# A change to a kernel

A Trainium2 kernel in Tile. Each change is traced through the code before it is run; then its result is given, and at the end why.

## The inputs

From the reference program:

~~~python
kernel_name = 'mk_cond_seq_d2_seqx_r2_ed7e4c'
~~~

The reference program's inputs, by name, type and shape:

~~~text
x: float32 [128, 128, 1024]
itok_B_1_2: int32 [128]
L0_cond_W_down: float32 [3, 1024, 512]
L0_cond_b_down: float32 [3, 512]
L0_cond_W_up: float32 [3, 512, 1024]
L0_cond_b_up: float32 [3, 1024]
L0_cond_gamma: float32 [3, 1024]
L0_cond_beta: float32 [3, 1024]
L1_cond_W_down: float32 [3, 1024, 512]
L1_cond_b_down: float32 [3, 512]
L1_cond_W_up: float32 [3, 512, 1024]
L1_cond_b_up: float32 [3, 1024]
L1_cond_ln_w: float32 [3, 1024]
L1_cond_ln_b: float32 [3, 1024]
~~~

## The kernel

This version passes the check below.

~~~python
import heapq
import itertools
from contextlib import ExitStack
import concourse.bass as bass
import concourse.tile as tile
from concourse import mybir
from concourse.bass import ds, ts
from concourse._compat import with_exitstack
F32 = mybir.dt.float32
I32 = mybir.dt.int32
AF = mybir.ActivationFunctionType
ALU = mybir.AluOpType
ENG = mybir.EngineType
AX = mybir.AxisListType
IN_ORDER = mybir.DependencyInfo(mybir.DependencyClass.NoSync, mybir.DependencyReason.DATA)
P = 128
SQ = 32
NQ = P // SQ
LN_EPS = 1e-05
@with_exitstack
def kernel_body(
    ctx: ExitStack,
    tc: tile.TileContext,
    x: bass.AP,
    itok: bass.AP,
    layers: list,
    out: bass.AP,
):
    nc = tc.nc
    B, S, H = x.shape
    R, _, K = layers[0][0].shape
    assert S == P and B == P and H == 2 * K and R == 3
    NPAIR = (B - R + 1) // 2
    W = H
    FIRST = ["B11", "B21", "T3", "B22", "T1", "T2", "T4"]
    ORDER = ["B11", "B21", "T2", "T1", "T3", "B22", "T4"]
    const = ctx.enter_context(tc.tile_pool(name="const", bufs=1))
    wpool = ctx.enter_context(tc.tile_pool(name="weights", bufs=1))
    work = ctx.enter_context(tc.tile_pool(name="work", bufs=2))
    small = ctx.enter_context(tc.tile_pool(name="small", bufs=3))
    psum = ctx.enter_context(tc.tile_pool(name="psum", bufs=2, space=bass.MemoryType.PSUM))
    dram = ctx.enter_context(tc.tile_pool(name="mid", bufs=1, space=bass.MemoryType.DRAM))
    NI = NPAIR + 1
    hd = [dram.tile([2, S, K], F32, tag=f"hd{n}", name=f"hd{n}") for n in range(NI)]
    mid = [dram.tile([2, S, H], F32, tag=f"mid{n}", name=f"mid{n}") for n in range(NI)]
    scratch = {
        (layer, up): {
            t: dram.tile([P, R, W], F32, tag=f"{t}_{layer}{up}", name=f"{t}_{layer}{up}")
            for t in ("T1", "T2", "T3", "T4")
        }
        for layer in range(2)
        for up in (0, 1)
    }
    def flat(tag, bufs, name, size=2048):
        return work.tile([P, size], F32, tag=tag, name=name, bufs=bufs)
    def block_rows(layer, up, name, q, r):
        w = layers[layer][2 if up else 0]
        rows, cols = w.shape[1] // NQ, w.shape[2] // 2
        k, n = int(name[1]) - 1, int(name[2]) - 1
        src = w[r, ds(q * rows + k * rows // 2, rows // 2), ts(n, cols)]
        return src.rearrange("(j i) c -> i j c", i=SQ)
    def load_block(dst, layer, up, name, roles):
        cols = layers[layer][2 if up else 0].shape[2] // 2
        for q in range(NQ):
            for k, r in enumerate(roles):
                nc.sync.dma_start(
                    dst[ts(q, SQ), k].rearrange("p (j c) -> p j c", c=cols),
                    block_rows(layer, up, name, q, r),
                )
    def weight_tile(name):
        return wpool.tile([P, R, W], F32, tag="w", name=name, bufs=8)
    def table(v, tag):
        t = wpool.tile([P, R, H], F32, tag=tag, name=tag)[:, :, 0 : v.shape[1]]
        nc.scalar.dma_start(t, v.rearrange("(o r) n -> o r n", o=1).to_broadcast((P, R, v.shape[1])))
        return t
    def bias_table(v, tag):
        n = v.shape[1] // 2
        t = table(v, tag)
        nc.vector.tensor_tensor(t[:, :, n:], t[:, :, n:], t[:, :, 0:n], ALU.subtract)
        return t
    def first_weights():
        t = {}
        for name in ("B11", "B21", "B12", "B22"):
            t[name] = weight_tile(name + "_00")
            load_block(t[name], 0, 0, name, range(R))
        return t
    def first_sums(t):
        for name in ("T1", "T2", "T4"):
            t[name] = weight_tile(name + "_00")
        for r in range(R):
            nc.vector.tensor_tensor(t["T1"][:, r], t["B12"][:, r], t["B11"][:, r], ALU.subtract)
            nc.vector.tensor_tensor(t["T2"][:, r], t["B22"][:, r], t["T1"][:, r], ALU.subtract)
        for r in range(R):
            nc.vector.tensor_tensor(t["B12"][:, r], t["B22"][:, r], t["B12"][:, r], ALU.subtract)
            nc.vector.tensor_tensor(t["T4"][:, r], t["B21"][:, r], t["T2"][:, r], ALU.subtract)
        t["T3"] = t.pop("B12")
    def load_later(layer, up, r):
        u = wpool.tile([P, 3, W], F32, tag="bu", name="sums_u")
        v = wpool.tile([P, 3, W], F32, tag="gamma", name="sums_v")
        for k, name in enumerate(("B11", "B12", "B22")):
            load_block(u[:, k : k + 1], layer, up, name, [r])
        load_block(v[:, 0:1], layer, up, "B21", [r])
        return u, v
    def later_sums(layer, up, r, u, v):
        nc.vector.tensor_tensor(v[:, 1], u[:, 1], u[:, 0], ALU.subtract)
        nc.vector.tensor_tensor(v[:, 2], u[:, 2], v[:, 1], ALU.subtract)
        nc.vector.tensor_tensor(u[:, 1], u[:, 2], u[:, 1], ALU.subtract)
        nc.vector.tensor_tensor(v[:, 0], v[:, 0], v[:, 2], ALU.subtract)
        for name, src in (("T1", v[:, 1]), ("T2", v[:, 2]), ("T3", u[:, 1]), ("T4", v[:, 0])):
            nc.sync.dma_start(scratch[layer, up][name][:, r], src)
    def load_weight(t, layer, up, name):
        t[name] = weight_tile(f"{name}_{layer}{up}")
        if name[0] == "B":
            load_block(t[name], layer, up, name, range(R))
        else:
            nc.sync.dma_start(t[name], scratch[layer, up][name])
    area = flat("s", 3, "sorting", 1792)
    used = [0]
    def f32(shape, name):
        n = 1
        for k in shape[1:]:
            n *= k
        piece = area[:, used[0] : used[0] + n]
        used[0] += n
        assert used[0] <= 1152
        if len(shape) == 3:
            piece = piece.rearrange("p (a b) -> p a b", b=shape[2])
        return piece
    def clamped(raw, shape, name):
        low = f32(shape, name)
        nc.vector.tensor_scalar(low, raw, float(-R), float(R - 1), ALU.max, ALU.min)
        wrap = f32(shape, name)
        nc.vector.tensor_scalar(wrap, low, 0.0, float(R), ALU.is_lt, ALU.mult)
        nc.vector.tensor_tensor(low, low, wrap, ALU.add)
        return low
    raw_row = const.tile([P, B], I32, name="raw_row")
    nc.sync.dma_start(raw_row, itok.rearrange("(o b) -> o b", o=1).to_broadcast((P, B)))
    raw_col = const.tile([P, 1], I32, name="raw_col")
    nc.sync.dma_start(raw_col, itok.rearrange("(b o) -> b o", o=1))
    weights = first_weights()
    iota_i = const.tile([P, B], I32, name="iota_i")
    nc.gpsimd.iota(iota_i, [[1, B]], base=0, channel_multiplier=0)
    iota_c = const.tile([P, 1], I32, name="iota_c")
    nc.gpsimd.iota(iota_c, [[0, 1]], base=0, channel_multiplier=1)
    iota_row, iota_col = f32([P, B], "iota_row"), f32([P, 1], "iota_col")
    nc.vector.tensor_copy(iota_row, iota_i)
    nc.vector.tensor_copy(iota_col, iota_c)
    mhalf = const.tile([P, 2], F32, name="mhalf")
    nc.vector.memset(mhalf, -0.5)
    eps = const.tile([P, 1], F32, name="eps")
    nc.vector.memset(eps, LN_EPS)
    role_row = clamped(raw_row, [P, B], "role_row")
    role_col = clamped(raw_col, [P, 1], "role_col")
    eq, lower = f32([P, B], "eq"), f32([P, B], "lower")
    nc.vector.tensor_scalar(eq, role_row, role_col, None, ALU.is_equal)
    nc.vector.tensor_scalar(lower, iota_row, iota_col, None, ALU.is_lt)
    nc.vector.tensor_tensor(lower, lower, eq, ALU.mult)
    rank = f32([P, 1], "rank")
    nc.vector.tensor_reduce(rank, lower, AX.X, ALU.add)
    count = f32([P, R], "count")
    hit = f32([P, B], "hit")
    for r in range(R):
        nc.vector.tensor_scalar(hit, role_row, float(r), None, ALU.is_equal)
        nc.vector.tensor_reduce(count[:, r : r + 1], hit, AX.X, ALU.add)
    count_i = const.tile([P, R], I32, name="count_i")
    nc.vector.tensor_copy(count_i, count)
    odd_i = const.tile([P, R], I32, name="odd_i")
    nc.vector.tensor_scalar(odd_i, count_i, 1, None, ALU.bitwise_and)
    odd, even = f32([P, R], "odd"), f32([P, R], "even")
    nc.vector.tensor_copy(odd, odd_i)
    nc.vector.tensor_tensor(even, count, odd, ALU.subtract)
    own = f32([P, 3], "own")
    nc.vector.memset(own, 0.0)
    pref = f32([P, R, 3], "pref")
    nc.vector.memset(pref, 0.0)
    sel = f32([P, R], "sel")
    for r in range(R):
        nc.vector.tensor_copy(pref[:, r, 0:1], even[:, r : r + 1])
        if r:
            nc.vector.tensor_tensor(
                pref[:, r, 1:2], pref[:, r - 1, 1:2], even[:, r - 1 : r], ALU.add
            )
            nc.vector.tensor_tensor(
                pref[:, r, 2:3], pref[:, r - 1, 2:3], odd[:, r - 1 : r], ALU.add
            )
        nc.vector.tensor_scalar(sel[:, r : r + 1], role_col, float(r), None, ALU.is_equal)
        nc.vector.scalar_tensor_tensor(
            own, pref[:, r], sel[:, r : r + 1], own, ALU.mult, ALU.add
        )
    slot, left, move = f32([P, 1], "slot"), f32([P, 1], "left"), f32([P, 1], "move")
    nc.vector.tensor_tensor(slot, own[:, 1:2], rank, ALU.add)
    nc.vector.tensor_tensor(left, rank, own[:, 0:1], ALU.is_ge)
    nc.vector.scalar_tensor_tensor(
        move, own[:, 2:3], float(B - R + 1), slot, ALU.add, ALU.subtract
    )
    nc.vector.scalar_tensor_tensor(slot, move, left, slot, ALU.mult, ALU.add)
    onehot = f32([P, B], "onehot")
    nc.vector.tensor_scalar(onehot, iota_row, slot, None, ALU.is_equal)
    def gathered(col, name):
        wide = f32([P, SQ], name + "_wide")
        nc.vector.tensor_copy(wide, col.to_broadcast((P, SQ)))
        ps = psum.tile([P, 512], F32, tag="a", name=name + "_ps", bufs=2)
        nc.tensor.matmul(ps[0:SQ, 0:B], wide, onehot, start=True, stop=True)
        t = const.tile([1, B], I32, name=name)
        nc.vector.tensor_copy(t, ps[0:1, 0:B])
        return t
    zero = area[:, 1152:1792]
    nc.gpsimd.memset(zero, 0.0)
    for t in ("b", "e"):
        for k in range(3):
            ps = psum.tile([P, 512], F32, tag=t, name=f"{t}_{k}", bufs=3)
            nc.tensor.matmul(ps, zero[:, 0:P], zero[:, P:640], start=True, stop=True)
    perm = gathered(iota_col, "perm")
    role = gathered(role_col, "role")
    def reg(t, s, engines, top):
        return nc.values_load(
            t[0:1, s : s + 1],
            engines=engines,
            min_val=0,
            max_val=top,
            skip_runtime_bounds_check_because="computed on the chip, always in this range",
        )
    def roles(n, engines):
        if n < NPAIR:
            r = reg(role, 2 * n, engines, R - 1)
            return [r, r]
        return [reg(role, 2 * n + s, engines, R - 1) for s in range(2)]
    def samples(n, engine):
        return [reg(perm, 2 * n + s, [engine], B - 1) for s in range(2)]
    def quartered(t, srcs):
        for s, src in enumerate(srcs):
            n = src.shape[-1] // NQ
            for q in range(NQ):
                nc.sync.dma_start(
                    t[s][ts(q, SQ)], src[:, ts(q, n)].rearrange("(a t) c -> t a c", t=SQ)
                )
    def x_of(layer, n, engine):
        if layer:
            return [mid[n][s] for s in range(2)]
        return [x[ds(i, 1)].rearrange("o s h -> (o s) h") for i in samples(n, engine)]
    def winograd_sums(dst, a):
        half = a.shape[2] // 2
        a11, a12, a21, a22 = (a[:, i, ts(k, half)] for i in range(2) for k in range(2))
        nc.gpsimd.tensor_tensor(dst[:, 1], a11, a21, ALU.subtract)
        nc.gpsimd.tensor_tensor(a21, a21, a22, ALU.add)
        nc.gpsimd.tensor_tensor(dst[:, 0], a21, a11, ALU.subtract)
        nc.gpsimd.tensor_tensor(dst[:, 2], a12, dst[:, 0], ALU.subtract)
    def product(ps, a, w, r, cols, start=False):
        n = a.shape[1]
        for j in range(n):
            nc.tensor.matmul(
                ps[:, 0:cols],
                a[:, j],
                w[:, ds(r, 1), ts(j, cols)],
                start=start and j == 0,
                stop=j == n - 1,
                skip_group_check=True,
            )
    BANKS = {"b": 3, "a": 2, "e": 3}
    def bank(t, tag):
        return psum.tile([P, 512], F32, tag=t, name=f"{t}{tag}", bufs=BANKS[t])
    def seeded(t, tag, bias, r, cols):
        ps = bank(t, tag)
        k = "be".index(t)
        nc.scalar.copy(ps[:, 0:cols], bias[:, ds(r, 1), ts(k, cols)].rearrange("p o n -> p (o n)"))
        return ps
    def item_products(item, cols):
        n, a, w, rr, sums = item.n, item.a, item.w, item.rr, item.sums
        half = a.shape[2] // 2
        A = lambda i, k: a[:, i, ts(k, half)]
        ps = {}
        seed = lambda t, key, r: ps.update({key: seeded(t, item.tag, item.bias, r, cols)})
        if n < NPAIR:
            r = rr[0]
            def s1():
                product(ps["b"], A(0, 0), w["B11"], r, cols)
                item.begin(0, 0, ps["b"])
            def s2():
                ps["a"] = bank("a", item.tag)
                product(ps["a"], A(0, 1), w["B21"], r, cols, True)
                item.end(0, 0, ps["a"])
            def s3():
                product(ps["b"], sums[:, 0], w["T2"], r, cols)
                item.begin(0, 1, ps["b"])
            def s4():
                product(ps["e"], A(1, 0), w["T1"], r, cols)
                item.begin(1, 1, ps["e"])
            def s5():
                product(ps["b"], sums[:, 1], w["T3"], r, cols)
                item.end(1, 1, ps["b"])
            def s6():
                product(ps["e"], sums[:, 2], w["B22"], r, cols)
                item.end(0, 1, ps["e"])
            def s7():
                product(ps["b"], A(1, 1), w["T4"], r, cols)
                item.whole(1, 0, ps["b"])
            steps = [(2 * i, f) for i, f in enumerate((s1, s2, s3, s4, s5, s6, s7))]
            return steps + [(-4, lambda: seed("b", "b", r)), (1.5, lambda: seed("e", "e", r))]
        def left_over(s):
            r = rr[s]
            def t1():
                product(ps[s, "b"], A(s, 0), w["B11"], r, cols)
                item.begin(s, 1, ps[s, "b"])
                product(ps[s, "b"], A(s, 1), w["B21"], r, cols)
                item.whole(s, 0, ps[s, "b"])
            def t2():
                product(ps[s, "e"], A(s, 0), w["T1"], r, cols)
                product(ps[s, "e"], A(s, 1), w["B22"], r, cols)
                item.end(s, 1, ps[s, "e"])
            return [
                (6 * s - 4, lambda: seed("b", (s, "b"), r)),
                (6 * s - 1, lambda: seed("e", (s, "e"), r)),
                (6 * s, t1),
                (6 * s + 3, t2),
            ]
        return left_over(0) + left_over(1)
    class Down:
        LOAD, REST, PREPARE = -11.9, -11.8, -8.8
        def __init__(self, layer, n, w, tables):
            self.layer, self.n, self.w, self.bias = layer, n, w, tables[0]
            self.tag = f"d{layer}_{n}"
        def load(self):
            self.xq = [
                flat("q", 4, f"xq{self.tag}_{s}", H).rearrange("p (a c) -> p a c", a=NQ)
                for s in range(2)
            ]
            quartered(self.xq, x_of(self.layer, self.n, ENG.SP))
        def load_rest(self):
            pass
        def prepare(self):
            self.a = flat("t", 3, "xT" + self.tag).rearrange("p (s j c) -> p s j c", s=2, c=P)
            for s in range(2):
                nc.vector.transpose(
                    self.a[:, s].rearrange("p j (a t) -> p j a t", t=SQ),
                    self.xq[s].rearrange("p a (j i) -> p j a i", i=SQ),
                )
            self.sums = None
            if self.n < NPAIR:
                self.sums = flat("s", 3, "S" + self.tag, 1792)[:, 0:1536].rearrange(
                    "p (m j c) -> p m j c", m=3, c=P
                )
                winograd_sums(self.sums, self.a)
            self.rr = roles(self.n, [ENG.PE, ENG.Activation])
        def products(self):
            return [(0 if self.n < NPAIR else -0.5, self.first)] + item_products(self, K // 2)
        def first(self):
            self.h = flat("h", 2, "h" + self.tag, K * 2).rearrange("p (s n) -> p s n", s=2)
        def part(self, s, k):
            return self.h[:, s, ts(k, K // 2)]
        def begin(self, s, k, ps):
            nc.scalar.copy(self.part(s, k), ps[:, 0 : K // 2])
        def end(self, s, k, ps):
            y = self.part(s, k)
            nc.vector.tensor_tensor(y, ps[:, 0 : K // 2], y, ALU.add)
            nc.scalar.activation(y, y, AF.Gelu)
        def whole(self, s, k, ps):
            nc.scalar.activation(self.part(s, k), ps[:, 0 : K // 2], AF.Gelu)
        def finish(self):
            at = 12.5
            return [(at, lambda: nc.scalar.dma_start(hd[self.n].rearrange("s p n -> p s n"), self.h))]
    class Up:
        LOAD, REST, PREPARE = -11.5, -7, -5.5
        def __init__(self, layer, n, w, tables):
            self.layer, self.n, self.w, self.tables = layer, n, w, tables
            self.bias = tables[0]
            self.tag = f"u{layer}_{n}"
        def load(self):
            self.hq = flat("q", 4, "hq" + self.tag, H).rearrange(
                "p (s a c) -> p s a c", s=2, a=NQ
            )
            quartered([self.hq[:, s] for s in range(2)], [hd[self.n][s] for s in range(2)])
        def load_rest(self):
            self.x = flat("t", 3, "x" + self.tag).rearrange("p (s n) -> p s n", s=2)
            for s, src in enumerate(x_of(self.layer, self.n, ENG.SP)):
                nc.sync.dma_start(self.x[:, s], src)
        def prepare(self):
            both = flat("s", 3, "hT" + self.tag, 1792)
            self.a = both[:, 0:1024].rearrange("p (s j c) -> p s j c", s=2, c=P)
            for s in range(2):
                nc.vector.transpose(
                    self.a[:, s].rearrange("p j (a t) -> p j a t", t=SQ),
                    self.hq[:, s].rearrange("p a (j i) -> p j a i", i=SQ),
                )
            self.sums = None
            if self.n < NPAIR:
                self.sums = both[:, 1024:1792].rearrange("p (m j c) -> p m j c", m=3, c=P)
                winograd_sums(self.sums, self.a)
            self.rr = roles(self.n, [ENG.PE, ENG.DVE, ENG.Pool, ENG.Activation])
            self.stat = small.tile([P, 2, 2], F32, tag="stat", name="stat" + self.tag)
        def products(self):
            return item_products(self, H // 2)
        def part(self, s, k):
            return self.x[:, s, ts(k, H // 2)]
        def begin(self, s, k, ps):
            y = self.part(s, k)
            nc.vector.tensor_tensor(y, ps, y, ALU.add)
        def end(self, s, k, ps):
            y = self.part(s, k)
            nc.vector.scalar_tensor_tensor(
                y, ps, 1.0, y, ALU.mult, ALU.add, accum_out=self.stat[:, s, k : k + 1]
            )
        whole = end
        def finish(self):
            steps = []
            for s in range(2):
                t = (10.4 if self.n < NPAIR else 6 * s + 3.4) if s == 0 else 12.4
                one = lambda n: small.tile([P, 2], F32, tag=n, name=n + self.tag, bufs=6)
                box = {}
                row = lambda k, s=s: self.tables[k][:, ds(self.rr[s], 1), :].rearrange(
                    "p o n -> p (o n)"
                )
                def squares(s=s, box=box, one=one):
                    part, box["m"], box["v"] = one("part"), one("mean"), one("var")
                    nc.scalar.mul(part, self.stat[:, s], -1.0 / H)
                    m, v = box["m"][:, 0:1], box["v"][:, 0:1]
                    nc.scalar.activation(m, part[:, 0:1], AF.Identity, bias=part[:, 1:2])
                    box["o"] = flat("q", 4, f"o{self.tag}_{s}", H)
                    nc.scalar.activation(box["o"], self.x[:, s], AF.Square, bias=m, accum_out=v)
                    nc.scalar.activation(v, v, AF.Identity, bias=eps, scale=1.0 / H)
                    nc.gpsimd.tensor_tensor(v, v, mhalf[:, 0:1], ALU.pow)
                def scaled(s=s, box=box, row=row):
                    nc.vector.scalar_tensor_tensor(
                        box["o"], self.x[:, s], box["m"][:, 0:1], row(1), ALU.add, ALU.mult
                    )
                def stored(s=s, box=box, row=row):
                    o, v = box["o"], box["v"][:, 0:1]
                    if s == 0:
                        nc.scalar.mul(o, o, v)
                        nc.gpsimd.tensor_tensor(o, o, row(2), ALU.add)
                    else:
                        nc.vector.scalar_tensor_tensor(o, o, v, row(2), ALU.mult, ALU.add)
                    if self.layer == 0:
                        dst = mid[self.n][s]
                    else:
                        i = reg(perm, 2 * self.n + s, [ENG.SP], B - 1)
                        dst = out[ds(i, 1)].rearrange("o s h -> (o s) h")
                    nc.sync.dma_start(dst, o)
                steps += [(t, squares), (t + 1.3, scaled), (t + 3.1, stored)]
            return steps
    SLOTS = 7
    events = []
    count_ = itertools.count()
    def at(time, step):
        heapq.heappush(events, (time, next(count_), step))
    bd = [bias_table(layers[0][1], "beta")]
    first_sums(weights)
    state = {(0, 0): (weights, bd)}
    later = [(layer, up, r) for layer, up in ((0, 1), (1, 0), (1, 1)) for r in range(R)]
    phases = [(0, 0), (0, 1), (1, 0), (1, 1)]
    def begin(ph):
        layer, up = ph
        v = layers[layer]
        if up:
            state[ph] = ({}, [bias_table(v[3], "bu"), table(v[4], "gamma")])
        else:
            state[ph] = ({}, [bias_table(v[1], "bu")])
    def move_bias(ph):
        state[ph] = (state[ph][0], [bias_table(layers[ph[0]][1], "beta")])
    def make(ph, n, box):
        layer, up = ph
        box["item"] = (Up if up else Down)(layer, n, *state[ph])
    sequence = list(range(NPAIR // 2)) + [NPAIR] + list(range(NPAIR // 2, NPAIR))
    for k, ph in enumerate(phases):
        for m, n in enumerate(sequence):
            base = SLOTS * (k * NI + m)
            box = {}
            kind = Up if ph[1] else Down
            at(base + kind.LOAD, lambda ph=ph, n=n, box=box: (make(ph, n, box), box["item"].load()))
            at(base + kind.REST, lambda box=box: box["item"].load_rest())
            def go(box=box, base=base):
                item = box["item"]
                item.prepare()
                for time, step in item.products() + item.finish():
                    at(base + time, step)
            at(base + kind.PREPARE, go)
            if ph == (1, 0) and m == NI // 2:
                at(base, lambda: move_bias((1, 0)))
        if k + 1 < len(phases):
            nxt = phases[k + 1]
            at(base - 2 * SLOTS, lambda nxt=nxt: begin(nxt))
            if nxt[1]:
                end = base + 2 * SLOTS - 1
                at(end, lambda nxt=nxt: state[nxt][1].append(table(layers[nxt[0]][5], "beta")))
            names = FIRST if k == 0 else ORDER
            for i, name in enumerate(ORDER):
                free = 2 * ORDER.index(names[i - 1]) if i else -SLOTS
                at(base + free + 0.75, lambda nxt=nxt, name=name: load_weight(state[nxt][0], *nxt, name))
    for i, job in enumerate(later):
        uv = []
        at(SLOTS * (4 + 2 * i) + 0.25, lambda job=job, uv=uv: uv.extend(load_later(*job)))
        at(SLOTS * (5 + 2 * i) + 0.25, lambda job=job, uv=uv: later_sums(*job, *uv))
    issued = {}
    traced = nc.cur_bb.bb.instructions
    while events:
        step = heapq.heappop(events)[2]
        before = len(traced)
        step()
        for i in traced[before:]:
            if str(i.engine).split('.')[-1] not in "PE".split(): continue
            last = issued.get(i.engine)
            if last is not None:
                tc.add_manual_dep(i, last.name, IN_ORDER, reason="order of the steps")
            issued[i.engine] = i
_INS = [
    "x", "itok_B_1_2",
    "L0_cond_W_down", "L0_cond_b_down", "L0_cond_W_up", "L0_cond_b_up", "L0_cond_gamma", "L0_cond_beta",
    "L1_cond_W_down", "L1_cond_b_down", "L1_cond_W_up", "L1_cond_b_up", "L1_cond_ln_w", "L1_cond_ln_b",
]
def kernel(**inputs):
    import numpy as _np
    import concourse.bacc as _bacc
    import concourse.tile as _tile
    from concourse import mybir as _mybir
    from concourse.bass_utils import run_bass_kernel_spmd as _run
    nc = _bacc.Bacc("TRN2", target_bir_lowering=False, num_devices=1)
    arrays, args = {}, []
    for name in _INS:
        a = _np.ascontiguousarray(inputs[name])
        arrays[f"in_{name}_dram"] = a
        args.append(nc.dram_tensor(f"in_{name}_dram", a.shape, _mybir.dt.from_np(a.dtype), kind="ExternalInput").ap())
    shape = inputs["x"].shape
    out = nc.dram_tensor("out_0_dram", shape, F32, kind="ExternalOutput").ap()
    with _tile.TileContext(nc) as tc:
        kernel_body(tc, args[0], args[1], [args[2:8], args[8:14]], out)
    r = _run(nc, [arrays], core_ids=[0])
    return r.results[0]["out_0_dram"]
~~~

## The check

Each version is built for the chip and then run in the instruction-level simulator with its race detector on. The run must end, and the outputs must be finite and agree with the reference within bounds. A version can fail by a data race, a semaphore race, a deadlock, NaN or inf, wrong values, a read of memory that it has not written, or a refusal by the build. The simulator fills memory that was never written with NaN and refuses most reads of bytes that still belong to an earlier tile. Tile gives a tile its slot at its first write; tiles of one tag take their slots in the order in which the code first writes them, while other ready work may be reordered; a deadlock over slots is found when the kernel is built.

## Change 1, to the kernel above

~~~diff
--- before.py
+++ after.py
@@ -76,8 +76,9 @@
     def bias_table(v, tag):
         n = v.shape[1] // 2
         t = table(v, tag)
-        nc.vector.tensor_tensor(t[:, :, n:], t[:, :, n:], t[:, :, 0:n], ALU.subtract)
-        return t
+        def subtract():
+            nc.vector.tensor_tensor(t[:, :, n:], t[:, :, n:], t[:, :, 0:n], ALU.subtract)
+        return t, subtract
     def first_weights():
         t = {}
         for name in ("B11", "B21", "B12", "B22"):
@@ -269,7 +270,7 @@
         half = a.shape[2] // 2
         A = lambda i, k: a[:, i, ts(k, half)]
         ps = {}
-        seed = lambda t, key, r: ps.update({key: seeded(t, item.tag, item.bias, r, cols)})
+        seed = lambda t, key, r: ps.update({key: seeded(t, item.tag, item.ph.bias, r, cols)})
         if n < NPAIR:
             r = rr[0]
             def s1():
@@ -295,7 +296,7 @@
                 product(ps["b"], A(1, 1), w["T4"], r, cols)
                 item.whole(1, 0, ps["b"])
             steps = [(2 * i, f) for i, f in enumerate((s1, s2, s3, s4, s5, s6, s7))]
-            return steps + [(-4, lambda: seed("b", "b", r)), (1.5, lambda: seed("e", "e", r))]
+            return steps + [(item.SEED, lambda: seed("b", "b", r)), (1.5, lambda: seed("e", "e", r))]
         def left_over(s):
             r = rr[s]
             def t1():
@@ -308,16 +309,17 @@
                 product(ps[s, "e"], A(s, 1), w["B22"], r, cols)
                 item.end(s, 1, ps[s, "e"])
             return [
-                (6 * s - 4, lambda: seed("b", (s, "b"), r)),
+                (6 * s + item.SEED, lambda: seed("b", (s, "b"), r)),
                 (6 * s - 1, lambda: seed("e", (s, "e"), r)),
                 (6 * s, t1),
                 (6 * s + 3, t2),
             ]
         return left_over(0) + left_over(1)
     class Down:
-        LOAD, REST, PREPARE = -11.9, -11.8, -8.8
-        def __init__(self, layer, n, w, tables):
-            self.layer, self.n, self.w, self.bias = layer, n, w, tables[0]
+        LOAD, REST, PREPARE, SEED = -11.9, -11.8, -8.8, -4
+        def __init__(self, ph, n):
+            self.ph, self.layer, self.n, self.w = ph, ph.layer, n, ph.weights
+            layer = ph.layer
             self.tag = f"d{layer}_{n}"
         def load(self):
             self.xq = [
@@ -359,10 +361,10 @@
             at = 12.5
             return [(at, lambda: nc.scalar.dma_start(hd[self.n].rearrange("s p n -> p s n"), self.h))]
     class Up:
-        LOAD, REST, PREPARE = -11.5, -7, -5.5
-        def __init__(self, layer, n, w, tables):
-            self.layer, self.n, self.w, self.tables = layer, n, w, tables
-            self.bias = tables[0]
+        LOAD, REST, PREPARE, SEED = -11.5, -7, -5.5, -4
+        def __init__(self, ph, n):
+            self.ph, self.layer, self.n, self.w = ph, ph.layer, n, ph.weights
+            layer = ph.layer
             self.tag = f"u{layer}_{n}"
         def load(self):
             self.hq = flat("q", 4, "hq" + self.tag, H).rearrange(
@@ -406,7 +408,7 @@
                 t = (10.4 if self.n < NPAIR else 6 * s + 3.4) if s == 0 else 12.4
                 one = lambda n: small.tile([P, 2], F32, tag=n, name=n + self.tag, bufs=6)
                 box = {}
-                row = lambda k, s=s: self.tables[k][:, ds(self.rr[s], 1), :].rearrange(
+                row = lambda t, s=s: t[:, ds(self.rr[s], 1), :].rearrange(
                     "p o n -> p (o n)"
                 )
                 def squares(s=s, box=box, one=one):
@@ -420,15 +422,15 @@
                     nc.gpsimd.tensor_tensor(v, v, mhalf[:, 0:1], ALU.pow)
                 def scaled(s=s, box=box, row=row):
                     nc.vector.scalar_tensor_tensor(
-                        box["o"], self.x[:, s], box["m"][:, 0:1], row(1), ALU.add, ALU.mult
+                        box["o"], self.x[:, s], box["m"][:, 0:1], row(self.ph.gamma), ALU.add, ALU.mult
                     )
                 def stored(s=s, box=box, row=row):
                     o, v = box["o"], box["v"][:, 0:1]
                     if s == 0:
                         nc.scalar.mul(o, o, v)
-                        nc.gpsimd.tensor_tensor(o, o, row(2), ALU.add)
+                        nc.gpsimd.tensor_tensor(o, o, row(self.ph.beta), ALU.add)
                     else:
-                        nc.vector.scalar_tensor_tensor(o, o, v, row(2), ALU.mult, ALU.add)
+                        nc.vector.scalar_tensor_tensor(o, o, v, row(self.ph.beta), ALU.mult, ALU.add)
                     if self.layer == 0:
                         dst = mid[self.n][s]
                     else:
@@ -442,49 +444,63 @@
     count_ = itertools.count()
     def at(time, step):
         heapq.heappush(events, (time, next(count_), step))
-    bd = [bias_table(layers[0][1], "beta")]
+    class Phase:
+        def __init__(self, layer, up):
+            self.layer, self.up, self.weights = layer, up, {}
+            self.vectors = layers[layer][3:] if up else layers[layer][1:2]
+        def load_bias(self, tag):
+            self.next_bias, self.subtract = bias_table(self.vectors[0], tag)
+        def set_bias(self):
+            self.subtract()
+            self.bias = self.next_bias
+        def load_gamma(self):
+            self.gamma = table(self.vectors[1], "gamma")
+        def load_beta(self):
+            self.beta = table(self.vectors[2], "beta")
+    phases = [Phase(layer, up) for layer in range(2) for up in (0, 1)]
+    phases[0].load_bias("beta")
+    phases[0].set_bias()
+    phases[0].weights = weights
     first_sums(weights)
-    state = {(0, 0): (weights, bd)}
-    later = [(layer, up, r) for layer, up in ((0, 1), (1, 0), (1, 1)) for r in range(R)]
-    phases = [(0, 0), (0, 1), (1, 0), (1, 1)]
-    def begin(ph):
-        layer, up = ph
-        v = layers[layer]
-        if up:
-            state[ph] = ({}, [bias_table(v[3], "bu"), table(v[4], "gamma")])
-        else:
-            state[ph] = ({}, [bias_table(v[1], "bu")])
-    def move_bias(ph):
-        state[ph] = (state[ph][0], [bias_table(layers[ph[0]][1], "beta")])
-    def make(ph, n, box):
-        layer, up = ph
-        box["item"] = (Up if up else Down)(layer, n, *state[ph])
+    later = [(ph.layer, ph.up, r) for ph in phases[1:] for r in range(R)]
     sequence = list(range(NPAIR // 2)) + [NPAIR] + list(range(NPAIR // 2, NPAIR))
     for k, ph in enumerate(phases):
         for m, n in enumerate(sequence):
             base = SLOTS * (k * NI + m)
             box = {}
-            kind = Up if ph[1] else Down
-            at(base + kind.LOAD, lambda ph=ph, n=n, box=box: (make(ph, n, box), box["item"].load()))
+            kind = Up if ph.up else Down
+            def load(box=box, ph=ph, n=n, kind=kind, m=m):
+                box["item"] = kind(ph, n)
+                if ph is phases[2] and m == 0:
+                    box["item"].SEED = -0.6
+                box["item"].load()
+            at(base + kind.LOAD, load)
             at(base + kind.REST, lambda box=box: box["item"].load_rest())
             def go(box=box, base=base):
                 item = box["item"]
                 item.prepare()
                 for time, step in item.products() + item.finish():
                     at(base + time, step)
-            at(base + kind.PREPARE, go)
-            if ph == (1, 0) and m == NI // 2:
-                at(base, lambda: move_bias((1, 0)))
+            at(base + (-7.2 if ph is phases[2] and m < 3 else kind.PREPARE), go)
         if k + 1 < len(phases):
             nxt = phases[k + 1]
-            at(base - 2 * SLOTS, lambda nxt=nxt: begin(nxt))
-            if nxt[1]:
-                end = base + 2 * SLOTS - 1
-                at(end, lambda nxt=nxt: state[nxt][1].append(table(layers[nxt[0]][5], "beta")))
+            if nxt.up:
+                at(base - 2 * SLOTS, lambda nxt=nxt: nxt.load_bias("bu"))
+                at(base - 2 * SLOTS + 3, nxt.set_bias)
+                at(base - 2 * SLOTS, nxt.load_gamma)
+                at(base + 2 * SLOTS - 1, nxt.load_beta)
+            else:
+                at(base + 1.6, lambda nxt=nxt: nxt.load_bias("bu"))
+                at(base + 4.2, nxt.set_bias)
+                at(base + SLOTS * NI // 2, lambda nxt=nxt: nxt.load_bias("beta"))
+                at(base + SLOTS * NI // 2 + 3, nxt.set_bias)
             names = FIRST if k == 0 else ORDER
             for i, name in enumerate(ORDER):
                 free = 2 * ORDER.index(names[i - 1]) if i else -SLOTS
-                at(base + free + 0.75, lambda nxt=nxt, name=name: load_weight(state[nxt][0], *nxt, name))
+                at(
+                    base + free + 0.75,
+                    lambda nxt=nxt, name=name: load_weight(nxt.weights, nxt.layer, nxt.up, name),
+                )
     for i, job in enumerate(later):
         uv = []
         at(SLOTS * (4 + 2 * i) + 0.25, lambda job=job, uv=uv: uv.extend(load_later(*job)))
@@ -496,7 +512,6 @@
         before = len(traced)
         step()
         for i in traced[before:]:
-            if str(i.engine).split('.')[-1] not in "PE".split(): continue
             last = issued.get(i.engine)
             if last is not None:
                 tc.add_manual_dep(i, last.name, IN_ORDER, reason="order of the steps")
~~~

### Trace

1. The hunks in order.
- `bias_table` returns the tile and a deferred VectorE `subtract`. Tags `bu` and `beta`, one slot each.
- `seed` reads `item.ph.bias` at seed time, and the seed time of PSUM tag `b` becomes `item.SEED`.
- `Down` and `Up` take a `Phase`, with `SEED = -4`.
- `row` takes `self.ph.gamma` or `self.ph.beta`.
- `Phase` replaces `state`, with new load times for `bu` and `beta` in phase 2. Phase 2 gets `SEED = -0.6` at m=0 and prepare at -7.2 for m<3. This touches tags `q`, `t` and `s`.
- The PE filter is removed, so every engine is chained by `IN_ORDER`.

2. Constants: NPAIR = 126//2 = 63, NI = 64, `base = 7*(64k+m)`. The last bases of phases 0, 1, 2 are L = 441, 889, 1337. The left-over item n=63 sits at m=31, since `range(NPAIR // 2)` holds 31 entries. With every engine in step order, the question for each tag is whether a first write is traced while all slots still have readers traced later. Such a write could close a cycle.

3. Tag `bu`, one slot.
- The last `sums_u` (i=8) is loaded at 140.25 and read at 147.25.
- Phase 1 bias is loaded at 427 and subtracted at 430. Its first seed is at 448-4 = 444.
- Its last reader is the `e` seed of the item at 889, at 890.5. The next load is `at(base + 1.6, ...)` = 890.6, after that reader.
- `set_bias` runs at 893.2. Does phase 2 read `ph.bias` before it exists? The default seed would fall at 896-4 = 892. `box["item"].SEED = -0.6` moves it to 895.4, and it is set in `load` (884.1) before `go` (888.8) reads it. Item m=1 seeds at 899.
- Phase 3 loads `bu` at 1323, after phase 2 left it (step 4), and subtracts at 1326. Its first seed is at 1340.

4. Tag `beta`, one slot.
- Phase 0 bias is subtracted at once, and its last seed is at 442.5.
- `load_beta` runs at 454, and the first `stored` is at 448+10.4+3.1 = 461.5. The last `stored` is at 889+15.5 = 904.5.
- Phase 2 reloads its bias at 889+224 = 1113, and `set_bias` runs at 1116.
- The item at base 1113 is m=31, the left-over. It seeds at 1109, 1112, 1115 and 1118. The first three read `bu` and the last reads the subtracted `beta` copy. Both tiles hold `layers[1][1]` with the same subtraction.
- Item m=32 seeds at 1116, tied with `set_bias`. That event was pushed while the schedule was built, so its counter is lower and it runs first.
- The last phase 2 seed is at 1338.5, `load_beta` at 1350, and the first read at 1357.5.

5. Tag `gamma`. It is loaded at 427 (`sums_v` done at 147.25), first read at 459.7 and last read at 902.7. It is loaded again at 1323. `vectors = layers[layer][3:]` gives indices 3, 4, 5 for bias, gamma and beta, matching `row(1)` to gamma and `row(2)` to beta.

6. Tag `t`, 3 slots. Up's `x` lives from base-7 to base+13.7 (`scaled`, s=1). Down's `a` lives from base-8.8 to base+12 (`s7`). Both spans are under 21.
- At the 1→2 boundary the last three `x` tiles end at 888.7, 895.7 and 902.7. The moved prepares write at 888.8, 895.8 and 902.8, each 0.1 after a slot frees.
- Item m=3 prepares at 917-8.8 = 908.2, and the m=0 tile ends at 908.
- At 0→1 the Down tile at base 427 ends at 439, and the first `x` is written at 441.

7. Tag `q`, 4 slots. The `xq` pairs now live longer at the 1→2 boundary.
- m=0 holds two slots over 884.1–888.8. The `o` tiles of base 875 live over 885.4–888.5 and 887.4–890.5, which makes four. The last `hq` and the `o1` of base 868 both end at 883.5.
- m=1 holds 891.1–895.8 beside 892.4–895.5 and 894.4–897.5, four again.
- m=2 holds 898.1–902.8 beside 899.4–902.5 and 901.4–904.5, four again.
- Steady Up holds `hq`, `o0` and `o1`, three. The count never reaches five.

8. Tag `s`, 3 slots. Up's `both` spans -5.5 to +12 and Down's sums span -8.8 to +10. The last Up tiles end at 887, 894 and 901, before 888.8, 895.8 and 902.8. The `area` tile is read only before the event loop.

9. Tag `h` and PSUM.
- `h`, 2 slots, is written at +0 and stored at +12.5, under 14.
- `b`, 3 slots, spans -4 to +12. Around the left-over item at base B, time B-4 holds items B-14, B-7 and the first left-over seed. Time B+3 holds B-7, the second seed and B+7. That is three each time.
- `e` spans 1.5 to 10, and the left-over adds B-1..B+3 and B+5..B+9, at most two live.
- `stat` is written at +2 and last read at +12.4, within 3 slots.

10. Tag `w`, 8 slots with 7 held. B11 loads at L-6.25 into the spare slot. For k=0 the loads fall at L+0.75, 2.75, 4.75, 6.75, 8.75 and 10.75, each after `s1` to `s6` at L+0..10 frees a tile. The first uses are B21 at L+9, T2 at L+11, T1 (loaded at 8.75) at L+13 and T3 (loaded at 10.75) at L+15. Every key of `nxt.weights` exists before its lookup, and `self.w` is the same dict.

11. Seeded accumulation. The Trainium skill, page "PSUM — Partial Sum Buffer", states that ScalarE writes leave the written-bits alone, and that a matmul without the start flag adds only where the bit is set. The matmuls `nc.tensor.matmul(ps, zero[:, 0:P], zero[:, P:640], start=True, stop=True)` set all 512 columns of the six `b` and `e` banks. Later `start=True` products go only to `a`. Moving one seed to 895.4 keeps it ahead of `s1` at 896.

12. The new order edges. Each edge points from an instruction to the one traced before it on the same engine, and steps 3 to 10 show that trace order is a valid schedule for the slots of the tags they follow, so no cycle forms over those. Neighbours such as `nc.scalar.mul(part, ...)` and the activation reading `part` still carry the read-after-write that Tile tracks on the tile. The DRAM reads of `hd`, `mid` and `scratch` are ordered by tile dependencies, not by queue order. How `add_manual_dep` treats register loads, DMA issues or a pair that already has an edge is not in the printed lines.

13. Weighing. No certain fault was found. Tight places are the 0.1 margins on `t`, held by the -7.2 prepare, the 0.1 margin on `bu` (890.5 against 890.6) and the full count of four on `q`. The riskiest new access is the first phase 2 seed reading the fresh `bu` tile. It is closed by `at(base + 4.2, nxt.set_bias)` at 893.2 ahead of `SEED = -0.6` at 895.4. The remaining risk lies in the builder's handling of the wider order edges. The version is expected to pass.

Verdict before the run: it passes the check (chance of passing: 77 in 100).

### Result

The version passed the check. It also gave the right result on a Trainium2 chip.

## Why change 1 passed

A near version deadlocked:

~~~text
DeadlockException: Deadlock detected!
Tile bu_10415 (needed by I-10416, InstDMACopy from kernel.py::74) is waiting for a slot of tag 'bu' (without tag= or offset=, a tile's tag is its name) of pool 'weights' (bufs=1); all of that tag's slots are held by bu_5097.
If the tiles on a line above must be live at the same time, raise bufs= for their tag or give some of them another tag.
  line 524, in kernel: with _tile.TileContext(nc) as tc:
~~~

From that version to this one (the hunks that bear on the fault; 7 others are left out):

~~~diff
--- before.py
+++ after.py
@@ -77,6 +77,7 @@
         n = v.shape[1] // 2
         t = table(v, tag)
-        nc.vector.tensor_tensor(t[:, :, n:], t[:, :, n:], t[:, :, 0:n], ALU.subtract)
-        return t
+        def subtract():
+            nc.vector.tensor_tensor(t[:, :, n:], t[:, :, n:], t[:, :, 0:n], ALU.subtract)
+        return t, subtract
     def first_weights():
         t = {}
@@ -270,5 +271,5 @@
         A = lambda i, k: a[:, i, ts(k, half)]
         ps = {}
-        seed = lambda t, key, r: ps.update({key: seeded(t, item.tag, item.bias, r, cols)})
+        seed = lambda t, key, r: ps.update({key: seeded(t, item.tag, item.ph.bias, r, cols)})
         if n < NPAIR:
             r = rr[0]
@@ -296,5 +297,5 @@
                 item.whole(1, 0, ps["b"])
             steps = [(2 * i, f) for i, f in enumerate((s1, s2, s3, s4, s5, s6, s7))]
-            return steps + [(-4, lambda: seed("b", "b", r)), (1.5, lambda: seed("e", "e", r))]
+            return steps + [(item.SEED, lambda: seed("b", "b", r)), (1.5, lambda: seed("e", "e", r))]
         def left_over(s):
             r = rr[s]
@@ -465,6 +469,11 @@
             base = SLOTS * (k * NI + m)
             box = {}
-            kind = Up if ph[1] else Down
-            at(base + kind.LOAD, lambda ph=ph, n=n, box=box: (make(ph, n, box), box["item"].load()))
+            kind = Up if ph.up else Down
+            def load(box=box, ph=ph, n=n, kind=kind, m=m):
+                box["item"] = kind(ph, n)
+                if ph is phases[2] and m == 0:
+                    box["item"].SEED = -0.6
+                box["item"].load()
+            at(base + kind.LOAD, load)
             at(base + kind.REST, lambda box=box: box["item"].load_rest())
             def go(box=box, base=base):
@@ -473,17 +482,24 @@
                 for time, step in item.products() + item.finish():
                     at(base + time, step)
-            at(base + kind.PREPARE, go)
-            if ph == (1, 0) and m == NI // 2:
-                at(base, lambda: move_bias((1, 0)))
+            at(base + (-7.2 if ph is phases[2] and m < 3 else kind.PREPARE), go)
         if k + 1 < len(phases):
             nxt = phases[k + 1]
-            at(base - 2 * SLOTS, lambda nxt=nxt: begin(nxt))
-            if nxt[1]:
-                end = base + 2 * SLOTS - 1
-                at(end, lambda nxt=nxt: state[nxt][1].append(table(layers[nxt[0]][5], "beta")))
+            if nxt.up:
+                at(base - 2 * SLOTS, lambda nxt=nxt: nxt.load_bias("bu"))
+                at(base - 2 * SLOTS + 3, nxt.set_bias)
+                at(base - 2 * SLOTS, nxt.load_gamma)
+                at(base + 2 * SLOTS - 1, nxt.load_beta)
+            else:
+                at(base + 1.6, lambda nxt=nxt: nxt.load_bias("bu"))
+                at(base + 4.2, nxt.set_bias)
+                at(base + SLOTS * NI // 2, lambda nxt=nxt: nxt.load_bias("beta"))
+                at(base + SLOTS * NI // 2 + 3, nxt.set_bias)
             names = FIRST if k == 0 else ORDER
             for i, name in enumerate(ORDER):
                 free = 2 * ORDER.index(names[i - 1]) if i else -SLOTS
-                at(base + free + 0.75, lambda nxt=nxt, name=name: load_weight(state[nxt][0], *nxt, name))
+                at(
+                    base + free + 0.75,
+                    lambda nxt=nxt, name=name: load_weight(nxt.weights, nxt.layer, nxt.up, name),
+                )
     for i, job in enumerate(later):
         uv = []
@@ -492,11 +508,9 @@
     issued = {}
     traced = nc.cur_bb.bb.instructions
-    events = [e for e in events if e[0] < 1000]; heapq.heapify(events)
-    while events and events[0][0] < 1000:
+    while events:
         step = heapq.heappop(events)[2]
         before = len(traced)
         step()
         for i in traced[before:]:
-            if str(i.engine).split('.')[-1] not in "DVE Activation PE Pool SP".split(): continue
             last = issued.get(i.engine)
             if last is not None:
~~~

With `IN_ORDER` on every engine, a first write traced before the last reader of the slot it needs can close a cycle, and does so when both are on one engine. Tag `bu` has one slot (`bufs=1` in the message).

The near version chained DVE, Activation, PE, Pool and SP, but still ran `begin(nxt)` at `base - 2 * SLOTS`. For phase (1, 0) that is 889-14 = 875. There `table` issues `nc.scalar.dma_start` into a new `bu` tile. The phase (0, 1) bias is still read by `nc.scalar.copy` in `seeded` up to the `e` seed at 890.5. Those copies are chained behind the DMA on ScalarE, and the DMA waits for them to release the slot. The message names no phase, but line 74 is the DMA in `table`, and the near version stops at time 1000. With `begin` as in the first kernel, `table` makes only two tiles named `bu` before then, at 427 and 875: `bu_5097` and `bu_10415`. No program was built, so nothing reached a chip.

The original kernel had the same early load. Its filter chained only `"PE"`, so the seeds could be scheduled ahead of the waiting DMA.

The passing version holds through `at(base + 1.6, lambda nxt=nxt: nxt.load_bias("bu"))` at 890.6. `set_bias` follows at 893.2, and `SEED = -0.6` puts the first read at 895.4. Prepare at -7.2 keeps tag `t` within three slots. The rule comes from the code and the message.

The trace in hindsight. Step 3 decided it: the `bu` reload at 890.6 follows the last seed at 890.5. Step 13 named the fresh tile's first read as riskiest; the near run shows the reload itself carried the deadlock risk.

In step 9 the B-14 item's `b` tile ends at B-2, so the three named for time B-4 are live, and `e` has at most two live. In step 7 the end at 883.5 and the count of four hold.

Step 12 left `add_manual_dep` on register loads and DMA issues open; the build and run settle that.

To carry over. When a change chains all engines in trace order, check each one-slot tag: the DMA that first writes the new tile must be traced after the last reader of the old tile when both are issued on the same engine, and on different engines it can close a cycle if it is traced before that reader.
